# A change to a kernel

A Trainium2 kernel in Tile for eight cores. Each change is traced through the code before it is run; then its result is given, and at the end why.

## The inputs

From the reference program:

~~~python
kernel_name = 'mk_sandwich_d1_jaxref_r4_60825c'
~~~

The reference program's inputs, by name, type and shape, before any split over the cores:

~~~text
L0_attn_hidden_states: bfloat16 [4, 1024, 512]
L0_attn_Wq: bfloat16 [2048, 512]
L0_attn_bq: bfloat16 [2048]
L0_attn_Wk: bfloat16 [512, 512]
L0_attn_bk: bfloat16 [512]
L0_attn_Wv: bfloat16 [512, 512]
L0_attn_bv: bfloat16 [512]
L0_attn_Wo: bfloat16 [512, 2048]
L0_ffn_gate_w: bfloat16 [32, 512]
L0_ffn_bias_corr: bfloat16 [32]
L0_ffn_up_w: bfloat16 [32, 256, 512]
L0_ffn_down_w: bfloat16 [32, 512, 256]
L0_ffn_shared_up_w: bfloat16 [1024, 512]
L0_ffn_shared_down_w: bfloat16 [512, 1024]
~~~

## The kernel

This version passes the check below. Parts that the changes do not touch are left out, as marked.

~~~python
import contextlib
import numpy as np
import concourse.bass as bass
import concourse.tile as tile
from concourse import mybir
from concourse.libnrt import PhysicalAddress, get_dma_mask_from_physical, logical_to_physical_core_id
F = mybir.dt.float32
B = mybir.dt.bfloat16
U32 = mybir.dt.uint32
A = mybir.AluOpType
AF = mybir.ActivationFunctionType
X = mybir.AxisListType.X
PSUM = bass.MemoryType.PSUM
POOL = mybir.EngineType.Pool
GROUPS = [list(range(8))]
PAD = -(2.0 ** 99)
HIT = -(2.0 ** 100)
def input_shard_spec():
    c8 = ("core_a", "core_b", "hbm")
    return {
        "L0_attn_hidden_states": (("core_a", "core_b"), "hbm", None),
        "L0_attn_Wq": (c8, None),
        "L0_attn_Wo": (None, c8),
        "L0_ffn_up_w": (c8, None, None),
        "L0_ffn_down_w": (c8, None, None),
        "L0_ffn_shared_up_w": (c8, None),
        "L0_ffn_shared_down_w": (None, c8),
    }
def _phys(arm, rank):
    return logical_to_physical_core_id(arm.logical - arm.logical % 8 + rank)
def _mask(arm, src, dst):
    return get_dma_mask_from_physical(_phys(arm, src), _phys(arm, dst))
def _send(cc, arm, dst_rank, out_ap, in_ap, sem):
    pa = PhysicalAddress.from_phys(_phys(arm, dst_rank))
    cc.remote_dma(out_ap, in_ap, remote_sem=sem, pid=pa.pnc, routing_id=pa.rid,
                  dma_engine_mask=_mask(arm, arm.logical % 8, dst_rank))
def _constants():
# ... lines 38 to 45 left out
    c["iota"] = np.tile(np.arange(256)[None, :], (128, 1))
    c["row"] = 128 * rt[:, None]
    cb = np.concatenate([np.asarray(v, np.float32) for v in c.values()], 1)
    cols, off = {}, 0
    for k, v in c.items():
        cols[k] = (off, v.shape[1])
# ... lines 52 to 58 left out
        cols[k] = (off, v.shape[1])
        off += v.shape[1]
    return cb, cf, cols
def kernel(tc, ins, outs):
    import ml_dtypes
    nc = tc.nc
    V = nc.vector
# ... lines 66 to 71 left out
    xg = nc.dram_tensor("xg", [4096, 512], B)
    dense = nc.dram_tensor("dense", [4096 + 256, 512], B)
    with contextlib.ExitStack() as st:
        sb = st.enter_context(tc.tile_pool(name="sb", bufs=1))
        wk = st.enter_context(tc.tile_pool(name="wk", bufs=2))
        ps = st.enter_context(tc.tile_pool(name="ps", bufs=1, space=PSUM))
        def trp():
            return ps.tile([128, 8, 128], B, name="tr", tag="mm", bufs=4)
        def mmp(shape):
            return ps.tile(shape, F, name="mm", tag="mm", bufs=4)
        def pair(which):
            return ps.tile([128, 2, 512], F, name="pr" + which, tag="pr" + which)
        def after(dma, ins):
            tc.add_manual_dep(dma.ins, ins.ins.name,
                              mybir.DependencyInfo(mybir.DependencyClass.Sync, mybir.DependencyReason.DATA),
                              reason="the send takes the DMA engines first")
        def transpose8(blocks, dst, eng):
            tp = trp()
            for n, b_ in enumerate(blocks):
                nc.tensor.transpose(tp[:, n, :], b_, ident)
            n = len(blocks)
            if eng == "a":
                nc.scalar.copy(dst, tp[:, 0:n, :])
            else:
                V.tensor_copy(dst, tp[:, 0:n, :])
        nc.scalar.preload_act_table_set("natural_log_exp_and_others")
        x = sb.tile([128, 4, 512], B, name="x")
        cst = sb.tile([128, cb_.shape[1]], B, name="cst")
        csf = sb.tile([128, cf_.shape[1]], F, name="csf")
        early = sb.tile([128, 16384], B, name="early", tag="FIN")
        def part_of(o, cnt, pat=None, **kw):
            ap = early[:, o:o + cnt]
            return ap.rearrange(pat, **kw) if pat else ap
# ... lines 105 to 112 left out
        xT = part_of(14336, 2048, "p (t a f) -> p t a f", t=4, a=4)
        eun = sb.tile([128, 4, 2, 512], B, name="eun", tag="HS")
        edn = sb.tile([128, 4, 4, 256], B, name="edn", tag="YE")
# ... lines 116 to 121 left out
        gwn = sb.tile([32, 512], B, name="gwn")
# ... lines 123 to 125 left out
        brow = sb.tile([2, 1024], B, name="brow")
        nc.gpsimd.memset(brow[:, 0:512], 1.0)
        bqn = sb.tile([16, 128], B, name="bqn")
        gbr = sb.tile([1, 32], B, name="gbr")
# ... lines 130 to 137 left out
        zero = sb.tile([128, 544], B, name="zero")
        nc.gpsimd.memset(zero[:], 0.0)
        def C(name):
            o, n = ccol[name]
            return (csf if name in ("slot", "trash") else cst)[:, o:o + n]
        ident = C("ident")
        iota = C("iota")
        ones = sb.tile([128, 128], B, name="ones")
        V.memset(ones[:], 1.0)
        def const(v, name):
            t_ = sb.tile([128, 1], F, name=name)
            V.memset(t_[:], v)
            return t_
        eps5, eps6, neg1 = const(1e-5, "eps5"), const(1e-6, "eps6"), const(-1.0, "neg1")
        def ln_stats(src, name):
            s6 = wk.tile([128, 6], F, name=name + "6", tag="s6")
            V.bn_stats(s6[:], src)
            mv = wk.tile([128, 2], F, name=name + "mv", tag="mv")
            V.bn_aggr(mv[:], s6[:])
            rs = wk.tile([128, 1], F, name=name + "rs", tag="rs")
            nc.scalar.activation(rs[:], mv[:, 1:2], AF.Ln, bias=eps5[:])
            nc.scalar.activation(rs[:], rs[:], AF.Exp, scale=-0.5)
            return mv, rs
        xn = sb.tile([128, 4, 512], B, name="xn", tag="N")
        def ln1(t):
            mv, rs = ln_stats(x[:, t, :], f"l1{t}")
            V.tensor_scalar(xn[:, t, :], x[:, t, :], mv[:, 0:1], rs[:], A.subtract, A.mult)
            transpose8([xn[:, t, cc * 128:cc * 128 + 128] for cc in range(4)],
                       xnT[:, :, t * 128:t * 128 + 128], "a")
        big = sb.tile([128, 16384], B, name="big", tag="BIG")
        sqT = big[:, 0:8192].rearrange("p (h f) -> p h f", h=16)
        wqT = big[:, 8192:16384].rearrange("p (h c f) -> p h c f", h=16, c=4)
        for t in range(4):
            transpose8([x[:, t, cc * 128:cc * 128 + 128] for cc in range(4)], xT[:, t], "a")
        ln1(0)
        transpose8([wqn[:, h, cc * 128:cc * 128 + 128] for h in range(2) for cc in range(4)],
                   wqs.rearrange("p (h f) -> p h f", f=128), "v")
        wqd = big[:, 8192:16384].rearrange("p (r f) -> p r f", r=8)
        with tc.collective(replica_groups=GROUPS, shared_outs=[wqd], sems=1, stream="wq") as cc_:
            (s0,) = cc_.sems
            inc = cc_.remote_dma_broadcast_einops(wqd, wqs, remote_sem=s0, repeat="R p f -> S p R f")
            wq_sent = cc_.last_trigger
            cc_.wait_inc(s0, inc, acquire=[wqd])
        after(ld(out=eun[:], in_=i["ffn_up_w"].rearrange("e (h p) d -> p e h d", p=128)), wq_sent)
        after(ld(out=edn[:], in_=i["ffn_down_w"].rearrange("e (o p) h -> p e o h", p=128)), wq_sent)
# ... lines 183 to 190 left out
        for cc in range(4):
            nc.tensor.transpose(gwp[:, cc, 0:32], gwn[:, cc * 128:cc * 128 + 128], ident[0:32, 0:32])
        gwT = sb.tile([128, 4, 32], B, name="gwT")
# ... lines 194 to 196 left out
        bvb = sb.tile([128, 4, 128], F, name="bvb")
        nc.scalar.copy(bvb[:].rearrange("p g e -> p (g e)"), bvp[:])
        sk = sb.tile([128, 4, 512], B, name="sk", tag="S")
        vx = sb.tile([128, 4, 4, 129], B, name="vx", tag="T")
        nc.gpsimd.memset(vx[:, :, :, 128:129], 1.0)
        for t in range(4):
# ... lines 203 to 206 left out
            ek = wk.tile([128, 512], B, name="ek", tag="em")
# ... lines 208 to 213 left out
        kvs = sb.tile([128, 516], B, name="kvs")
# ... lines 215 to 224 left out
        kvr = sb.tile([128, 516], B, name="kvr")
        with tc.collective(replica_groups=GROUPS, shared_outs=[kvr[:]], sems=1, stream="kv") as cc_:
            (s0,) = cc_.sems
            for arm in tc.SwitchCoreId([POOL], n=128):
                r_ = arm.logical % 8
                _send(cc_, arm, r_ ^ 1, kvr[:], kvs[:], s0)
                cc_.wait_inc(s0, _mask(arm, r_ ^ 1, r_).bit_count(), acquire=[kvr[:]])
        wst = sb.tile([128, 8, 1152], B, name="wst", tag="WO")
        sst = sb.tile([128, 8, 1024], B, name="sst")
        wos = sb.tile([128, 1152], B, name="wos")
        sos = sb.tile([128, 1024], B, name="sos")
        wonp = sb.tile([128, 2, 4, 128], B, name="wonp")
# ... lines 237 to 252 left out
        with tc.collective(replica_groups=GROUPS, shared_outs=[wst[:]], sems=1, stream="wo") as cc_:
            (s0,) = cc_.sems
            inc = cc_.remote_dma_broadcast_einops(wst[:], wos[:], remote_sem=s0, repeat="R p f -> S p R f")
            cc_.wait_inc(s0, inc, acquire=[wst[:]])
        with tc.collective(replica_groups=GROUPS, shared_outs=[sst[:]], sems=1, stream="sh") as cc_:
            (s0,) = cc_.sems
            inc = cc_.remote_dma_broadcast_einops(sst[:], sos[:], remote_sem=s0, repeat="R p f -> S p R f")
            wo_sent = cc_.last_trigger
            cc_.wait_inc(s0, inc, acquire=[sst[:]])
        dflat = dense[:, :].rearrange("(a b) c -> a (b c)", b=34).rearrange("a (n f) -> a n f", n=32)
        for n in range(4):
            after(ld(out=dflat[:, 8 * n:8 * n + 8, :], in_=zero[:].unsqueeze(1).broadcast_to([128, 8, 544])), wo_sent)
        def woT(h):
            return wst[:, h // 2, (h % 2) * 512:(h % 2) * 512 + 512]
        def wg(h):
            return wst[:, h // 2, 1024 + (h % 2) * 64:1024 + (h % 2) * 64 + 64]
        def suT(hb, cc):
            return sst[:, hb, cc * 128:cc * 128 + 128]
        def sdT(hb):
            return sst[:, hb, 512:1024]
        bqp = trp()
        nc.tensor.transpose(bqp[:, 0, 0:16], bqn[:], ident[0:16, 0:16])
        bq = sb.tile([128, 16], F, name="bq")
        bq1 = sb.tile([128, 16], F, name="bq1")
        V.tensor_copy(bq[:], bqp[:, 0, 0:16])
        V.tensor_scalar(bq1[:], bq[:], 1.0, None, A.add)
        kv = sb.tile([128, 4, 129], B, name="kv")
        ksb = sb.tile([128, 4, 32], B, name="ksb")
        def qhead(h):
            qp = mmp([128, 512])
            for cc in range(4):
                nc.tensor.matmul(qp[:], lhsT=wqT[:, h, cc, :], rhs=xnT[:, cc, :], start=cc == 0, stop=cc == 3)
            eq = wk.tile([128, 512], B, name="eq", tag="eq", bufs=3)
            nc.scalar.activation(eq[:], qp[:], AF.Exp, bias=bq[:, h:h + 1])
            em = wk.tile([128, 512], B, name="em", tag="em")
            V.tensor_scalar(em[:], eq[:], 1.0, None, A.min)
            V.scalar_tensor_tensor(out=sqT[:, h, :], in0=qp[:], scalar=bq1[:, h:h + 1], in1=em[:], op0=A.add, op1=A.max)
        rr = {}
        def norm(j):
            np_ = pair("n")[:, 0, :]
            for q4 in range(4):
                nc.tensor.matmul(np_[32 * q4:32 * q4 + 32, :], lhsT=ksb[:, j // 2, :], rhs=sqT[:, 2 * j + q4 % 2, :],
                                 start=True, stop=True, tile_position=(0, 32 * q4))
            r = rr[j] = wk.tile([128, 512], F, name="r", tag="r")
            nc.scalar.activation(r[:], np_, AF.Ln, bias=eps6[:])
            nc.scalar.activation(r[:], r[:], AF.Exp, scale=-1.0)
        def attend(j):
            ap_ = pair("a")
            for a in range(2):
                for q4 in range(4):
                    c0 = 64 * a + 32 * (q4 // 2)
                    nc.tensor.matmul(ap_[32 * q4:32 * q4 + 32, a, :], lhsT=kv[:, j // 2, c0:c0 + 32], rhs=sqT[:, 2 * j + q4 % 2, :],
                                     start=True, stop=True, tile_position=(0, 32 * q4))
            V.tensor_tensor(sqT[:, 2 * j:2 * j + 2, :], ap_[:], rr[j][:].unsqueeze(1).broadcast_to([128, 2, 512]), A.mult)
        AHEAD = 1
        for j in range(8 + AHEAD + 1):
            if j == AHEAD:
                V.tensor_tensor(kv[:].rearrange("p g e -> p (g e)"), kvs[:], kvr[:], A.add)
                V.tensor_copy(ksb[:], kv[:, :, 128:129].broadcast_to([128, 4, 32]))
            if j < 8:
                qhead(2 * j)
                qhead(2 * j + 1)
            if AHEAD <= j < 8 + AHEAD:
                norm(j - AHEAD)
            if j > AHEAD:
                attend(j - AHEAD - 1)
        gbp = mmp([128, 2, 32])
        nc.tensor.matmul(gbp[:, 0, :], lhsT=ones[0:1, :], rhs=gbr[:], start=True, stop=True)
        for cc in range(4):
            nc.tensor.matmul(gbp[:, 1, :], lhsT=ones[:], rhs=gwT[:, cc, :], start=cc == 0, stop=cc == 3)
        gbg = sb.tile([128, 2, 32], F, name="gbg")
        V.tensor_copy(gbg[:], gbp[:])
        gb, gsum = gbg[:, 0, :], gbg[:, 1, :]
        lxp = mmp([128, 4, 32])
        lx = sb.tile([128, 4, 32], F, name="lx")
        for t in range(4):
            for cc in range(4):
                nc.tensor.matmul(lxp[:, t, :], lhsT=xT[:, t, cc, :], rhs=gwT[:, cc, :], start=cc == 0, stop=cc == 3)
        V.tensor_copy(lx[:], lxp[:])
        x1 = sb.tile([128, 4, 512], F, name="x1")
        x1n = sb.tile([128, 4, 512], B, name="x1n", tag="S")
        x1T = sb.tile([128, 4, 512], B, name="x1T", tag="T")
        mall = sb.tile([128, 32, 4], B, name="mall")
        wall = sb.tile([128, 32, 4], B, name="wall")
        gsp = sb.tile([128, 4, 12], F, name="gsp")
        mkp = sb.tile([128, 4, 36], F, name="mkp")
        m8 = sb.tile([128, 2, 4, 8], F, name="m8")
# ... lines 340 to 342 left out
        scp = sb.tile([128, 4, 33], F, name="scp")
        nc.gpsimd.memset(scp[:, :, 32:33], 1e-20)
        cs = sb.tile([128, 4], F, name="cs")
        xgp = xg[:, :].rearrange("(r t p) c -> t r p c", r=8, t=4)
        zps = {}
        def proj(t):
            zps[t] = pair("na"[t % 2])
            for h in range(16):
                at = sqT[:, h, t * 128:t * 128 + 128]
                nc.tensor.matmul(zps[t][:, 0, :], lhsT=at, rhs=woT(h), start=h == 0, stop=h == 15)
                last = nc.tensor.matmul(zps[t][:, 1, 0:64], lhsT=at, rhs=wg(h), start=h == 0, stop=h == 15)
            return last
        def norms(t):
            zp, lz = zps[t][:, 0, :], zps[t][:, 1, 0:64]
            u = x1[:, t, :]
            st_ = {}
            def stats(src, k):
                s6 = wk.tile([128, 6], F, name=f"s6{k}{t}", tag="s6")
                V.bn_stats(s6[:], src)
                yield
                mv = wk.tile([128, 2], F, name=f"mv{k}{t}", tag="mv" + k)
                V.bn_aggr(mv[:], s6[:])
                rs = wk.tile([128, 1], F, name=f"rs{k}{t}", tag="rs" + k)
                nc.scalar.activation(rs[:], mv[:, 1:2], AF.Ln, bias=eps5[:])
                nc.scalar.activation(rs[:], rs[:], AF.Exp, scale=-0.5)
                st_[k] = mv, rs
                yield
            yield from stats(zp, "a")
            mv, rs = st_["a"]
            V.scalar_tensor_tensor(out=u, in0=zp, scalar=rs[:], in1=x[:, t, :], op0=A.mult, op1=A.add)
            yield
            yield from stats(u, "b")
            mv2, rs2 = st_["b"]
            lg = wk.tile([128, 32], F, name="lg", tag="lg")
            V.scalar_tensor_tensor(out=lg[:], in0=lz[:, 0:32], scalar=rs[:], in1=lx[:, t, :], op0=A.mult, op1=A.add)
            yield
            V.scalar_tensor_tensor(out=lg[:], in0=lz[:, 32:64], scalar=rs[:], in1=lg[:], op0=A.mult, op1=A.add)
            yield
            V.scalar_tensor_tensor(out=lg[:], in0=gsum, scalar=mv2[:, 0:1], in1=lg[:], op0=A.mult, op1=A.subtract)
            nc.scalar.activation(exs[:, t, :], lg[:], AF.Exp, scale=rs2[:])
            yield
            nr = wk.tile([128, 1], F, name="nr", tag="nr")
            V.scalar_tensor_tensor(out=nr[:], in0=mv2[:, 0:1], scalar=-1.0, in1=rs2[:], op0=A.mult, op1=A.mult)
            nc.scalar.activation(x1n[:, t, :], u, AF.Identity, scale=rs2[:], bias=nr[:])
            yield
            V.tensor_tensor(cs[:, t:t + 1], mv[:, 0:1], rs[:], A.mult)
            yield
        def route(t0):
            tt = slice(t0, t0 + 2)
            ex = exs[:, tt, :]
            sc = scp[:, tt, 0:32]
            V.tensor_scalar(ex, ex, 1.0, None, A.add)
            yield
            V.reciprocal(sc, ex)
            yield
            scc = wk.tile([128, 2, 32], F, name="scc", tag="scc")
            V.tensor_tensor(scc[:], sc, gb.unsqueeze(1).broadcast_to([128, 2, 32]), A.add)
            yield
            v4 = scc[:].rearrange("p t (g k) -> p (t g) k", k=4)
            mx = wk.tile([128, 16, 2], F, name="mx", tag="mx")
            sm = wk.tile([128, 16, 2], F, name="sm", tag="sm")
            V.tensor_tensor(mx[:], v4[:, :, 0:2], v4[:, :, 2:4], A.max)
            V.tensor_tensor(sm[:], v4[:, :, 0:2], v4[:, :, 2:4], A.add)
            yield
            ga = wk.tile([128, 16], F, name="ga", tag="ga")
            gm = wk.tile([128, 16], F, name="gm", tag="gm")
            V.tensor_tensor(ga[:], mx[:, :, 0], mx[:, :, 1], A.add)
            V.tensor_tensor(gm[:], sm[:, :, 0], sm[:, :, 1], A.max)
            yield
            V.tensor_tensor(gsp[:, tt, 0:8], ga[:].rearrange("p (t g) -> p t g", g=8), gm[:].rearrange("p (t g) -> p t g", g=8), A.max)
            yield
            for t in (t0, t0 + 1):
                V.max(m8[:, 0, t, :], gsp[:, t, :])
            yield
            V.memset(m8[:, 0, tt, 4:8], PAD)
            yield
            gr = wk.tile([128, 2, 12], F, name="gr", tag="gr")
            for t in (t0, t0 + 1):
                V.match_replace(gr[:, t - t0, :], m8[:, 0, t, :], gsp[:, t, :], HIT)
            yield
            for t in (t0, t0 + 1):
                V.scalar_tensor_tensor(out=mkp[:, t, 0:32].rearrange("p (g k) -> p g k", k=4),
                                       in0=gr[:, t - t0, 0:8].unsqueeze(2).broadcast_to([128, 8, 4]), scalar=HIT,
                                       in1=v4[:, 8 * (t - t0):8 * (t - t0) + 8], op0=A.is_equal, op1=A.mult)
            yield
            for t in (t0, t0 + 1):
                V.max(m8[:, 1, t, :], mkp[:, t, :])
            yield
            V.memset(m8[:, 1, tt, 4:8], PAD)
            yield
            mr = wk.tile([128, 2, 36], F, name="mr", tag="mr")
            for t in (t0, t0 + 1):
                V.match_replace(mr[:, t - t0, :], m8[:, 1, t, :], mkp[:, t, :], HIT)
            yield
            w = wk.tile([128, 2, 33], F, name="w", tag="w")
            ss = wk.tile([128, 2, 2], F, name="ss", tag="ss")
            for t in (t0, t0 + 1):
                V.scalar_tensor_tensor(out=w[:, t - t0, :], in0=mr[:, t - t0, 0:33], scalar=HIT, in1=scp[:, t, :],
                                       op0=A.is_equal, op1=A.mult, accum_out=ss[:, t - t0, 0:1])
            V.tensor_scalar(mall[:, :, tt], mr[:, :, 0:32].rearrange("p t e -> p e t"), HIT, None, A.is_equal)
            yield
            V.reciprocal(ss[:, :, 1], ss[:, :, 0])
            yield
            V.scalar_tensor_tensor(out=wall[:, :, tt].rearrange("p e t -> p t e"), in0=w[:, :, 0:32], scalar=2.5,
                                   in1=ss[:, :, 1:2].broadcast_to([128, 2, 32]), op0=A.mult, op1=A.mult)
            yield
        def together(*gens):
            gens = list(gens)
            while gens:
                for g in list(gens):
                    if next(g, gens) is gens:
                        gens.remove(g)
        def spread(cc_, a):
            inc = cc_.remote_dma_broadcast_einops(xgp[a], x1n[:, a, :], remote_sem=cc_.sems[a], repeat="R p f -> S R p f", exact_deps=True)
            cc_.wait_inc(cc_.sems[a], inc, acquire=[xgp[a]])
        exs = sb.tile([128, 4, 32], F, name="exs")
        euT = sb.tile([128, 4, 2, 4, 128], B, name="euT")
        edT = sb.tile([128, 4, 2, 512], B, name="edT")
        xx = sb.tile([128, 8192], B, name="xx", tag="WO")
        xe = xx[:, 0:4096].rearrange("p (s f) -> p s f", s=8)
        xeT = xx[:, 4096:8192].rearrange("p (e c f) -> p e c f", e=4, c=4)
        hs = sb.tile([128, 8, 512], B, name="hs", tag="HS")
        def blocks(n):
            e = n // 2
            tp = trp()
            if n % 2 == 0:
                src = [eun[:, e, hb, cc * 128:cc * 128 + 128] for hb in range(2) for cc in range(4)]
                dst = euT[:, e, :, :, :].rearrange("p h c f -> p (h c) f")
            else:
                src = [edn[:, e, ob, hb * 128:hb * 128 + 128] for hb in range(2) for ob in range(4)]
                dst = edT[:, e, :, :].rearrange("p h (o f) -> p (h o) f", f=128)
            for k, b_ in enumerate(src):
                nc.tensor.transpose(tp[:, k, :], b_, ident)
            return lambda: nc.scalar.copy(dst, tp[:])
        def share_up(hb):
            up = mmp([128, 512])
            for cc in range(4):
                nc.tensor.matmul(up[:], lhsT=suT(hb, cc), rhs=x1T[:, cc, :], start=cc == 0, stop=cc == 3)
            def done():
                rl = wk.tile([128, 512], B, name="rl2", tag="em")
                nc.scalar.activation(rl[:], up[:], AF.Relu)
                V.scalar_tensor_tensor(out=hs[:, hb, :], in0=up[:], scalar=0.0, in1=rl[:], op0=A.max, op1=A.mult)
            return done
        st.enter_context(tc.manual_schedule(engines={mybir.EngineType.PE, mybir.EngineType.Activation, mybir.EngineType.DVE, POOL}))
        with tc.collective(replica_groups=GROUPS, shared_outs=[xg[:, :]], sems=4, stream="xg") as cc_:
            proj(0)
            proj(1)
            together(norms(0))
            spread(cc_, 0)
            proj(2)
            together(norms(1))
            spread(cc_, 1)
            r01 = route(0)
            for _ in range(7):
                next(r01)
            proj(3)
            together(norms(2), r01)
            spread(cc_, 2)
            cp_ = [blocks(n) for n in range(4)]
            together(norms(3))
            spread(cc_, 3)
        r23 = route(2)
        for n in range(4):
            cp_[n]()
            if n < 2:
                cp_.append(blocks(4 + n))
        together(r23)
        cwp = mmp([128, 2, 128])
        nc.tensor.matmul(cwp[:, 0, :], lhsT=mall[:].rearrange("p e t -> p (e t)"), rhs=C("tri"), start=True, stop=True)
        nc.tensor.matmul(cwp[:, 1, :], lhsT=wall[:].rearrange("p e t -> p (e t)"), rhs=ident, start=True, stop=True)
        cw = sb.tile([128, 2, 128], B, name="cw")
        V.tensor_copy(cw[:], cwp[:])
        win = sb.tile([128, 2, 128], B, name="win")
        with tc.collective(replica_groups=GROUPS, shared_outs=[win[:]], sems=1, stream="wt") as cc_:
            (s0,) = cc_.sems
            inc = cc_.remote_dma_broadcast_einops(win[:].rearrange("p a f -> p (a f)"), cw[:].rearrange("p a f -> p (a f)"), remote_sem=s0,
                                                  rearrange="R (S e t) f -> S (e R t) f", sizes=dict(e=4, t=4))
            cc_.wait_inc(s0, inc, acquire=[win[:]])
        for n in range(4, 6):
            cp_[n]()
        for n in range(6, 8):
            blocks(n)()
        cin, wsl = win[:, 0, :], win[:, 1, :]
        cpp = mmp([128, 2])
        nc.tensor.matmul(cpp[:, 0:1], lhsT=C("pre"), rhs=cin[:, 127:128], start=True, stop=True)
        nc.tensor.matmul(cpp[:, 1:2], lhsT=C("inc"), rhs=cin[:, 127:128], start=True, stop=True)
        cpi = sb.tile([128, 2], F, name="cpi")
        V.tensor_copy(cpi[:], cpp[:])
        oa = sb.tile([128, 256], B, name="oa")
        oh = sb.tile([128, 256], B, name="oh")
        cpb = sb.tile([128, 128], B, name="cpb")
        nc.scalar.activation(cpb[:], ones[:], AF.Copy, scale=cpi[:, 0:1])
        V.tensor_scalar(oa[:], iota, cpi[:, 1:2], None, A.is_ge)
        V.scalar_tensor_tensor(out=oh[:], in0=iota, scalar=cpi[:, 0:1], in1=oa[:], op0=A.is_ge, op1=A.subtract)
        for t in range(4):
            transpose8([x1n[:, t, cc * 128:cc * 128 + 128] for cc in range(4)], x1T[:, :, t * 128:t * 128 + 128], "a")
        il = sb.tile([128, 8], F, name="il")
        gidx = sb.tile([128, 8], U32, name="gidx")
        def ohs(s):
            e, hf = s // 2, s % 2
            return oh[32 * e:32 * e + 32, hf * 128:hf * 128 + 128], slice(32 * e, 32 * e + 32)
        part = sb.tile([128, 4, 8, 512], B, name="part", tag="BIG")
        dv = dense[0:4096, :].rearrange("(s t p) c -> t s p c", s=8, t=4)
        rs_block = contextlib.ExitStack()
        rs = rs_block.enter_context(tc.collective(replica_groups=GROUPS, shared_outs=[part[:]], sems=4, stream="rs"))
        for e in range(4):
            gp = mmp([128, 2, 129])
            for hf in range(2):
                l_, pr = ohs(2 * e + hf)
                tp_ = (pr.start, 0)
                nc.tensor.matmul(gp[:, hf, 0:128], lhsT=l_, rhs=cin[pr, :], start=True, stop=False, tile_position=tp_)
                nc.tensor.matmul(gp[:, hf, 0:128], lhsT=l_, rhs=cpb[pr, :], start=False, stop=True, tile_position=tp_)
                nc.tensor.matmul(gp[:, hf, 128:129], lhsT=l_, rhs=C("row")[pr, :], start=True, stop=True, tile_position=tp_)
            for hf in range(2):
                s = 2 * e + hf
                j1 = wk.tile([128, 128], B, name="j1", tag="j1")
                V.tensor_scalar(j1[:], gp[:, hf, 0:128], C("slot")[:, hf:hf + 1], 0.0, A.is_le, A.add, accum_out=il[:, s:s + 1])
            s2 = slice(2 * e, 2 * e + 2)
            V.tensor_tensor(gidx[:, s2], il[:, s2], gp[:, :, 128], A.add)
            for s in (2 * e, 2 * e + 1):
                nc.gpsimd.indirect_dma_start(out=xe[:, s, :], out_offset=None, in_=xg[:, :],
                                             in_offset=bass.IndirectOffsetOnAxis(ap=gidx[:, s:s + 1], axis=0))
        gqs = [pair("n"), pair("a")]
        def gq(s):
            return gqs[s // 4][:, s // 2 % 2, s % 2 * 128:s % 2 * 128 + 128]
        for s in range(8):
            l_, pr = ohs(s)
            nc.tensor.matmul(gq(s), lhsT=l_, rhs=wsl[pr, :], start=True, stop=True, tile_position=(pr.start, 0))
        sup = [share_up(0), share_up(1)]
        ws = sb.tile([128, 8], F, name="ws")
        inv = sb.tile([128, 8], F, name="inv")
        sidx = sb.tile([128, 8], U32, name="sidx")
        def weights(e):
            for s in (2 * e, 2 * e + 1):
                j2 = wk.tile([128, 128], F, name="j2", tag="j2")
                V.scalar_tensor_tensor(out=j2[:], in0=iota[:, 0:128], scalar=il[:, s:s + 1], in1=gq(s), op0=A.is_equal, op1=A.mult, accum_out=ws[:, s:s + 1])
        ht = sb.tile([128, 4, 2, 256], B, name="ht", tag="N")
        ye = sb.tile([128, 8, 512], B, name="ye", tag="YE")
        def fetch(e):
            for hf in range(2):
                transpose8([xe[:, e * 2 + hf, cc * 128:cc * 128 + 128] for cc in range(4)],
                           xeT[:, e, :, hf * 128:hf * 128 + 128], "va"[hf])
        def up_e(e):
            hp = mmp([128, 2, 256])
            for hb in range(2):
                for cc in range(4):
                    nc.tensor.matmul(hp[:, hb, :], lhsT=euT[:, e, hb, cc, :], rhs=xeT[:, e, cc, :], start=cc == 0, stop=cc == 3)
            rl = wk.tile([128, 2, 256], B, name="rl", tag="em")
            nc.scalar.activation(rl[:], hp[:], AF.Relu)
            V.scalar_tensor_tensor(out=ht[:, e, :, :], in0=hp[:], scalar=0.0, in1=rl[:], op0=A.max, op1=A.mult)
        def down_e(e):
            yp = pair("na"[e % 2])
            first = None
            for hf in range(2):
                s = e * 2 + hf
                for hb in range(2):
                    nc.tensor.matmul(yp[:, hf, :], lhsT=ht[:, e, hb, hf * 128:hf * 128 + 128], rhs=edT[:, e, hb, :], start=hb == 0, stop=hb == 1)
            for hf in range(2):
                s = e * 2 + hf
                if hf:
                    V.tensor_scalar(ye[:, s, :], yp[:, hf, :], ws[:, s:s + 1], None, A.mult)
                else:
                    nc.scalar.activation(ye[:, s, :], yp[:, hf, :], AF.Copy, scale=ws[:, s:s + 1])
                sc_ = nc.gpsimd.indirect_dma_start(out=dense[:, :], out_offset=bass.IndirectOffsetOnAxis(ap=sidx[:, s:s + 1], axis=0),
                                                   in_=ye[:, s, :], in_offset=None, compute_op=A.add)
                if hf:
                    tc.declare_no_dep(sc_.ins, first.ins, reason="the two halves of an expert hold different tokens")
                first = sc_
        for e in range(4):
            weights(e)
        V.tensor_scalar(inv[:], il[:], 128.0, None, A.is_ge)
        V.tensor_tensor(inv[:], inv[:], C("trash"), A.mult)
        V.tensor_tensor(sidx[:], inv[:], gidx[:], A.add)
        sup[0]()
        sup[1]()
        fetch(0)
        sup = share_up(2)
        up_e(0)
        sup()
        fetch(1)
        sup = share_up(3)
        up_e(1)
        sup()
        fetch(2)
        down_e(0)
        up_e(2)
        fetch(3)
        down_e(1)
        up_e(3)
        down_e(2)
        sup = share_up(4)
        down_e(3)
        sup()
        for hb in range(5, 8):
            share_up(hb)()
        sps = []
        def share_down(t):
            sps.append(mmp([128, 512])[:])
            for hb in range(8):
                nc.tensor.matmul(sps[t], lhsT=hs[:, hb, t * 128:t * 128 + 128], rhs=sdT(hb), start=hb == 0, stop=False)
        share_down(0)
        share_down(1)
        for a in range(4):
            inc = rs.remote_dma_broadcast_einops(part[:, a], dv[a], remote_sem=rs.sems[a], rearrange="R S p f -> S p R f")
            rs.wait_inc(rs.sems[a], inc, acquire=[part[:, a]])
        rs_block.close()
        fin = early[:].rearrange("p (r f) -> p r f", r=8)
        ov = out.rearrange("b s c -> (b s) c").rearrange("(r t p) c -> t p r c", t=4, p=128)
        with tc.collective(replica_groups=GROUPS, shared_outs=[fin[:, 1:8, :]], sems=4, stream="out") as cc_:
            for t in range(4):
                if 0 < t < 3:
                    share_down(t + 1)
                sp = sps[t]
                for r_ in range(8):
                    nc.tensor.matmul(sp, lhsT=ident, rhs=part[:, t, r_, :], start=False, stop=r_ == 7)
                mv, rs = ln_stats(sp, f"l4{t}")
                nm = wk.tile([128, 1], F, name="nm", tag="nm")
                V.tensor_tensor(nm[:], mv[:, 0:1], rs[:], A.mult)
                zz = wk.tile([128, 512], F, name="zz", tag="r")
                V.scalar_tensor_tensor(out=zz[:], in0=sp, scalar=rs[:], in1=x1[:, t, :], op0=A.mult, op1=A.add)
                V.scalar_tensor_tensor(out=nm[:], in0=nm[:], scalar=-1.0, in1=cs[:, t:t + 1], op0=A.mult, op1=A.subtract)
                cols = slice(t * 512, t * 512 + 512)
                nc.scalar.activation(fin[:, 0, cols], zz[:], AF.Identity, bias=nm[:])
                for arm in tc.SwitchCoreId([POOL], n=128):
                    r_ = arm.logical % 8
                    if r_:
                        _send(cc_, arm, 0, fin[:, r_, cols], fin[:, 0, cols], cc_.sems[t])
                    else:
                        if t == 0:
                            cc_.wait_entry_barrier(synchronizes=[fin[:, 1:8, :]])
                        cc_.wait_inc(cc_.sems[t], sum(_mask(arm, k, 0).bit_count() for k in range(1, 8)), acquire=[fin[:, 1:8, cols]])
                nc.sync.dma_start(out=ov[t], in_=fin[:, :, cols])
~~~

## The check

Each version is built for the chip and then run in the instruction-level simulator with its race detector on. The run must end, and the outputs must be finite and agree with the reference within bounds. A version can fail by a data race, a semaphore race, a deadlock, NaN or inf, wrong values, a read of memory that it has not written, or a refusal by the build. The simulator fills memory that was never written with NaN and refuses most reads of bytes that still belong to an earlier tile. Tile gives a tile its slot at its first write; tiles of one tag take their slots in the order in which the code first writes them, while other ready work may be reordered; a deadlock over slots is found when the kernel is built.

## Change 1, to the kernel above

~~~diff
--- before.py
+++ after.py
@@ -148,19 +148,21 @@
             t_ = sb.tile([128, 1], F, name=name)
             V.memset(t_[:], v)
             return t_
-        eps5, eps6, neg1 = const(1e-5, "eps5"), const(1e-6, "eps6"), const(-1.0, "neg1")
-        def ln_stats(src, name):
+        eps5, eps6, neg1, one = const(1e-5, "eps5"), const(1e-6, "eps6"), const(-1.0, "neg1"), const(1.0, "one")
+        def ln_stats(src, name, mv=None):
             s6 = wk.tile([128, 6], F, name=name + "6", tag="s6")
             V.bn_stats(s6[:], src)
-            mv = wk.tile([128, 2], F, name=name + "mv", tag="mv")
-            V.bn_aggr(mv[:], s6[:])
+            if mv is None:
+                mv = wk.tile([128, 2], F, name=name + "mv", tag="mv")[:]
+            V.bn_aggr(mv, s6[:])
             rs = wk.tile([128, 1], F, name=name + "rs", tag="rs")
             nc.scalar.activation(rs[:], mv[:, 1:2], AF.Ln, bias=eps5[:])
             nc.scalar.activation(rs[:], rs[:], AF.Exp, scale=-0.5)
             return mv, rs
         xn = sb.tile([128, 4, 512], B, name="xn", tag="N")
+        mvx = sb.tile([128, 4, 2], F, name="mvx")
         def ln1(t):
-            mv, rs = ln_stats(x[:, t, :], f"l1{t}")
+            mv, rs = ln_stats(x[:, t, :], f"l1{t}", mvx[:, t, :])
             V.tensor_scalar(xn[:, t, :], x[:, t, :], mv[:, 0:1], rs[:], A.subtract, A.mult)
             transpose8([xn[:, t, cc * 128:cc * 128 + 128] for cc in range(4)],
                        xnT[:, :, t * 128:t * 128 + 128], "a")
@@ -304,6 +306,30 @@
                     nc.tensor.matmul(ap_[32 * q4:32 * q4 + 32, a, :], lhsT=kv[:, j // 2, c0:c0 + 32], rhs=sqT[:, 2 * j + q4 % 2, :],
                                      start=True, stop=True, tile_position=(0, 32 * q4))
             V.tensor_tensor(sqT[:, 2 * j:2 * j + 2, :], ap_[:], rr[j][:].unsqueeze(1).broadcast_to([128, 2, 512]), A.mult)
+        zps = {}
+        def proj(t, heads=range(16)):
+            if t not in zps:
+                zps[t] = (mmp([128, 512])[:], mmp([128, 64])[:]) if t == 0 else (lambda q: (q[:, 0, :], q[:, 1, 0:64]))(pair("na"[t % 2]))
+            z, lz = zps[t]
+            for h in heads:
+                at = sqT[:, h, t * 128:t * 128 + 128]
+                nc.tensor.matmul(z, lhsT=at, rhs=woT(h), start=h == 0, stop=h == 15)
+                nc.tensor.matmul(lz, lhsT=at, rhs=wg(h), start=h == 0, stop=h == 15)
+        gbg = sb.tile([128, 2, 32], F, name="gbg")
+        gb, ngs = gbg[:, 0, :], gbg[:, 1, :]
+        lx = sb.tile([128, 4, 32], F, name="lx")
+        def gate_terms():
+            gbp = mmp([128, 2, 32])
+            nc.tensor.matmul(gbp[:, 0, :], lhsT=ones[0:1, :], rhs=gbr[:], start=True, stop=True)
+            for cc in range(4):
+                nc.tensor.matmul(gbp[:, 1, :], lhsT=ones[:], rhs=gwT[:, cc, :], start=cc == 0, stop=cc == 3)
+            V.tensor_copy(gb, gbp[:, 0, :])
+            V.tensor_scalar(ngs, gbp[:, 1, :], -1.0, None, A.mult)
+            lxp = mmp([128, 4, 32])
+            for t in range(4):
+                for cc in range(4):
+                    nc.tensor.matmul(lxp[:, t, :], lhsT=xT[:, t, cc, :], rhs=gwT[:, cc, :], start=cc == 0, stop=cc == 3)
+            V.tensor_copy(lx[:], lxp[:])
         AHEAD = 1
         for j in range(8 + AHEAD + 1):
             if j == AHEAD:
@@ -312,23 +338,15 @@
             if j < 8:
                 qhead(2 * j)
                 qhead(2 * j + 1)
+            if j == 8:
+                proj(0, range(0, 6))
+            if j == 9:
+                gate_terms()
+                proj(0, range(6, 14))
             if AHEAD <= j < 8 + AHEAD:
                 norm(j - AHEAD)
             if j > AHEAD:
                 attend(j - AHEAD - 1)
-        gbp = mmp([128, 2, 32])
-        nc.tensor.matmul(gbp[:, 0, :], lhsT=ones[0:1, :], rhs=gbr[:], start=True, stop=True)
-        for cc in range(4):
-            nc.tensor.matmul(gbp[:, 1, :], lhsT=ones[:], rhs=gwT[:, cc, :], start=cc == 0, stop=cc == 3)
-        gbg = sb.tile([128, 2, 32], F, name="gbg")
-        V.tensor_copy(gbg[:], gbp[:])
-        gb, gsum = gbg[:, 0, :], gbg[:, 1, :]
-        lxp = mmp([128, 4, 32])
-        lx = sb.tile([128, 4, 32], F, name="lx")
-        for t in range(4):
-            for cc in range(4):
-                nc.tensor.matmul(lxp[:, t, :], lhsT=xT[:, t, cc, :], rhs=gwT[:, cc, :], start=cc == 0, stop=cc == 3)
-        V.tensor_copy(lx[:], lxp[:])
         x1 = sb.tile([128, 4, 512], F, name="x1")
         x1n = sb.tile([128, 4, 512], B, name="x1n", tag="S")
         x1T = sb.tile([128, 4, 512], B, name="x1T", tag="T")
@@ -344,57 +362,46 @@
         nc.gpsimd.memset(scp[:, :, 32:33], 1e-20)
         cs = sb.tile([128, 4], F, name="cs")
         xgp = xg[:, :].rearrange("(r t p) c -> t r p c", r=8, t=4)
-        zps = {}
-        def proj(t):
-            zps[t] = pair("na"[t % 2])
-            for h in range(16):
-                at = sqT[:, h, t * 128:t * 128 + 128]
-                nc.tensor.matmul(zps[t][:, 0, :], lhsT=at, rhs=woT(h), start=h == 0, stop=h == 15)
-                last = nc.tensor.matmul(zps[t][:, 1, 0:64], lhsT=at, rhs=wg(h), start=h == 0, stop=h == 15)
-            return last
         def norms(t):
-            zp, lz = zps[t][:, 0, :], zps[t][:, 1, 0:64]
+            zp, lz = zps[t]
             u = x1[:, t, :]
-            st_ = {}
-            def stats(src, k):
-                s6 = wk.tile([128, 6], F, name=f"s6{k}{t}", tag="s6")
-                V.bn_stats(s6[:], src)
-                yield
-                mv = wk.tile([128, 2], F, name=f"mv{k}{t}", tag="mv" + k)
-                V.bn_aggr(mv[:], s6[:])
-                rs = wk.tile([128, 1], F, name=f"rs{k}{t}", tag="rs" + k)
-                nc.scalar.activation(rs[:], mv[:, 1:2], AF.Ln, bias=eps5[:])
-                nc.scalar.activation(rs[:], rs[:], AF.Exp, scale=-0.5)
-                st_[k] = mv, rs
-                yield
-            yield from stats(zp, "a")
-            mv, rs = st_["a"]
+            s6 = wk.tile([128, 6], F, name=f"s6{t}", tag="s6")
+            V.bn_stats(s6[:], zp)
+            yield
+            mv = wk.tile([128, 2], F, name=f"mv{t}", tag="mva")
+            V.bn_aggr(mv[:], s6[:])
+            rs = wk.tile([128, 1], F, name=f"rsa{t}", tag="rsa")
+            nc.scalar.activation(rs[:], mv[:, 1:2], AF.Ln, bias=eps5[:])
+            nc.scalar.activation(rs[:], rs[:], AF.Exp, scale=-0.5)
+            yield
             V.scalar_tensor_tensor(out=u, in0=zp, scalar=rs[:], in1=x[:, t, :], op0=A.mult, op1=A.add)
-            yield
-            yield from stats(u, "b")
-            mv2, rs2 = st_["b"]
+            V.tensor_tensor(cs[:, t:t + 1], mv[:, 0:1], rs[:], A.mult)
+            yield
+            nmu = wk.tile([128, 1], F, name="nmu", tag="nmu")
+            V.scalar_tensor_tensor(out=nmu[:], in0=cs[:, t:t + 1], scalar=-1.0, in1=mvx[:, t, 0:1], op0=A.mult, op1=A.subtract)
+            sq = wk.tile([128, 512], B, name="sq", tag="eq", bufs=3)
+            rs2 = wk.tile([128, 1], F, name=f"rsb{t}", tag="rsb")
+            nc.scalar.activation(sq[:], u, AF.Square, bias=nmu[:], accum_out=rs2[:])
+            nc.scalar.activation(rs2[:], rs2[:], AF.Ln, scale=1.0 / 512, bias=eps5[:])
+            nc.scalar.activation(rs2[:], rs2[:], AF.Exp, scale=-0.5)
             lg = wk.tile([128, 32], F, name="lg", tag="lg")
             V.scalar_tensor_tensor(out=lg[:], in0=lz[:, 0:32], scalar=rs[:], in1=lx[:, t, :], op0=A.mult, op1=A.add)
             yield
             V.scalar_tensor_tensor(out=lg[:], in0=lz[:, 32:64], scalar=rs[:], in1=lg[:], op0=A.mult, op1=A.add)
             yield
-            V.scalar_tensor_tensor(out=lg[:], in0=gsum, scalar=mv2[:, 0:1], in1=lg[:], op0=A.mult, op1=A.subtract)
-            nc.scalar.activation(exs[:, t, :], lg[:], AF.Exp, scale=rs2[:])
+            V.scalar_tensor_tensor(out=lg[:], in0=ngs, scalar=nmu[:], in1=lg[:], op0=A.mult, op1=A.subtract)
+            sc = scp[:, t, 0:32]
+            nc.scalar.activation(sc, lg[:], AF.Exp, scale=rs2[:])
+            nc.scalar.activation(sc, sc, AF.Ln, bias=one[:])
+            nc.scalar.activation(sc, sc, AF.Exp, scale=-1.0)
             yield
             nr = wk.tile([128, 1], F, name="nr", tag="nr")
-            V.scalar_tensor_tensor(out=nr[:], in0=mv2[:, 0:1], scalar=-1.0, in1=rs2[:], op0=A.mult, op1=A.mult)
+            V.tensor_tensor(nr[:], nmu[:], rs2[:], A.mult)
             nc.scalar.activation(x1n[:, t, :], u, AF.Identity, scale=rs2[:], bias=nr[:])
-            yield
-            V.tensor_tensor(cs[:, t:t + 1], mv[:, 0:1], rs[:], A.mult)
             yield
         def route(t0):
             tt = slice(t0, t0 + 2)
-            ex = exs[:, tt, :]
             sc = scp[:, tt, 0:32]
-            V.tensor_scalar(ex, ex, 1.0, None, A.add)
-            yield
-            V.reciprocal(sc, ex)
-            yield
             scc = wk.tile([128, 2, 32], F, name="scc", tag="scc")
             V.tensor_tensor(scc[:], sc, gb.unsqueeze(1).broadcast_to([128, 2, 32]), A.add)
             yield
@@ -455,7 +462,6 @@
         def spread(cc_, a):
             inc = cc_.remote_dma_broadcast_einops(xgp[a], x1n[:, a, :], remote_sem=cc_.sems[a], repeat="R p f -> S R p f", exact_deps=True)
             cc_.wait_inc(cc_.sems[a], inc, acquire=[xgp[a]])
-        exs = sb.tile([128, 4, 32], F, name="exs")
         euT = sb.tile([128, 4, 2, 4, 128], B, name="euT")
         edT = sb.tile([128, 4, 2, 512], B, name="edT")
         xx = sb.tile([128, 8192], B, name="xx", tag="WO")
@@ -485,7 +491,7 @@
             return done
         st.enter_context(tc.manual_schedule(engines={mybir.EngineType.PE, mybir.EngineType.Activation, mybir.EngineType.DVE, POOL}))
         with tc.collective(replica_groups=GROUPS, shared_outs=[xg[:, :]], sems=4, stream="xg") as cc_:
-            proj(0)
+            proj(0, range(14, 16))
             proj(1)
             together(norms(0))
             spread(cc_, 0)
@@ -493,7 +499,7 @@
             together(norms(1))
             spread(cc_, 1)
             r01 = route(0)
-            for _ in range(7):
+            for _ in range(6):
                 next(r01)
             proj(3)
             together(norms(2), r01)
@@ -518,10 +524,6 @@
             inc = cc_.remote_dma_broadcast_einops(win[:].rearrange("p a f -> p (a f)"), cw[:].rearrange("p a f -> p (a f)"), remote_sem=s0,
                                                   rearrange="R (S e t) f -> S (e R t) f", sizes=dict(e=4, t=4))
             cc_.wait_inc(s0, inc, acquire=[win[:]])
-        for n in range(4, 6):
-            cp_[n]()
-        for n in range(6, 8):
-            blocks(n)()
         cin, wsl = win[:, 0, :], win[:, 1, :]
         cpp = mmp([128, 2])
         nc.tensor.matmul(cpp[:, 0:1], lhsT=C("pre"), rhs=cin[:, 127:128], start=True, stop=True)
@@ -534,8 +536,8 @@
         nc.scalar.activation(cpb[:], ones[:], AF.Copy, scale=cpi[:, 0:1])
         V.tensor_scalar(oa[:], iota, cpi[:, 1:2], None, A.is_ge)
         V.scalar_tensor_tensor(out=oh[:], in0=iota, scalar=cpi[:, 0:1], in1=oa[:], op0=A.is_ge, op1=A.subtract)
-        for t in range(4):
-            transpose8([x1n[:, t, cc * 128:cc * 128 + 128] for cc in range(4)], x1T[:, :, t * 128:t * 128 + 128], "a")
+        for n in range(4, 6):
+            cp_[n]()
         il = sb.tile([128, 8], F, name="il")
         gidx = sb.tile([128, 8], U32, name="gidx")
         def ohs(s):
@@ -543,8 +545,9 @@
             return oh[32 * e:32 * e + 32, hf * 128:hf * 128 + 128], slice(32 * e, 32 * e + 32)
         part = sb.tile([128, 4, 8, 512], B, name="part", tag="BIG")
         dv = dense[0:4096, :].rearrange("(s t p) c -> t s p c", s=8, t=4)
+        fin = early[:].rearrange("p (r f) -> p r f", r=8)
         rs_block = contextlib.ExitStack()
-        rs = rs_block.enter_context(tc.collective(replica_groups=GROUPS, shared_outs=[part[:]], sems=4, stream="rs"))
+        rs = rs_block.enter_context(tc.collective(replica_groups=GROUPS, shared_outs=[part[:], fin[:, 1:8, :]], sems=8, stream="rs"))
         for e in range(4):
             gp = mmp([128, 2, 129])
             for hf in range(2):
@@ -568,6 +571,10 @@
         for s in range(8):
             l_, pr = ohs(s)
             nc.tensor.matmul(gq(s), lhsT=l_, rhs=wsl[pr, :], start=True, stop=True, tile_position=(pr.start, 0))
+        for n in range(6, 8):
+            blocks(n)()
+        for t in range(4):
+            transpose8([x1n[:, t, cc * 128:cc * 128 + 128] for cc in range(4)], x1T[:, :, t * 128:t * 128 + 128], "a")
         sup = [share_up(0), share_up(1)]
         ws = sb.tile([128, 8], F, name="ws")
         inv = sb.tile([128, 8], F, name="inv")
@@ -613,62 +620,60 @@
         V.tensor_scalar(inv[:], il[:], 128.0, None, A.is_ge)
         V.tensor_tensor(inv[:], inv[:], C("trash"), A.mult)
         V.tensor_tensor(sidx[:], inv[:], gidx[:], A.add)
+        fetch(0)
         sup[0]()
         sup[1]()
-        fetch(0)
         sup = share_up(2)
         up_e(0)
         sup()
         fetch(1)
+        down_e(0)
+        up_e(1)
         sup = share_up(3)
-        up_e(1)
+        fetch(2)
+        down_e(1)
         sup()
-        fetch(2)
-        down_e(0)
         up_e(2)
+        sup = share_up(4)
         fetch(3)
-        down_e(1)
+        down_e(2)
+        sup()
         up_e(3)
-        down_e(2)
-        sup = share_up(4)
+        sup = share_up(5)
         down_e(3)
         sup()
-        for hb in range(5, 8):
+        for hb in range(6, 8):
             share_up(hb)()
         sps = []
         def share_down(t):
             sps.append(mmp([128, 512])[:])
             for hb in range(8):
                 nc.tensor.matmul(sps[t], lhsT=hs[:, hb, t * 128:t * 128 + 128], rhs=sdT(hb), start=hb == 0, stop=False)
-        share_down(0)
-        share_down(1)
+        for t in range(4):
+            share_down(t)
         for a in range(4):
             inc = rs.remote_dma_broadcast_einops(part[:, a], dv[a], remote_sem=rs.sems[a], rearrange="R S p f -> S p R f")
             rs.wait_inc(rs.sems[a], inc, acquire=[part[:, a]])
+        ov = out.rearrange("b s c -> (b s) c").rearrange("(r t p) c -> t p r c", t=4, p=128)
+        for t in range(4):
+            sp = sps[t]
+            for r_ in range(8):
+                nc.tensor.matmul(sp, lhsT=ident, rhs=part[:, t, r_, :], start=False, stop=r_ == 7)
+            mv, rsf = ln_stats(sp, f"l4{t}")
+            nm = wk.tile([128, 1], F, name="nm", tag="nm")
+            V.tensor_tensor(nm[:], mv[:, 0:1], rsf[:], A.mult)
+            zz = wk.tile([128, 512], F, name="zz", tag="r")
+            V.scalar_tensor_tensor(out=zz[:], in0=sp, scalar=rsf[:], in1=x1[:, t, :], op0=A.mult, op1=A.add)
+            V.scalar_tensor_tensor(out=nm[:], in0=nm[:], scalar=-1.0, in1=cs[:, t:t + 1], op0=A.mult, op1=A.subtract)
+            cols = slice(t * 512, t * 512 + 512)
+            nc.scalar.activation(fin[:, 0, cols], zz[:], AF.Identity, bias=nm[:])
+            for arm in tc.SwitchCoreId([POOL], n=128):
+                r_ = arm.logical % 8
+                if r_:
+                    _send(rs, arm, 0, fin[:, r_, cols], fin[:, 0, cols], rs.sems[t])
+                else:
+                    if t == 0:
+                        rs.wait_entry_barrier(synchronizes=[fin[:, 1:8, :]])
+                    rs.wait_inc(rs.sems[t], sum(_mask(arm, k, 0).bit_count() for k in range(1, 8)), acquire=[fin[:, 1:8, cols]])
+            nc.sync.dma_start(out=ov[t], in_=fin[:, :, cols])
         rs_block.close()
-        fin = early[:].rearrange("p (r f) -> p r f", r=8)
-        ov = out.rearrange("b s c -> (b s) c").rearrange("(r t p) c -> t p r c", t=4, p=128)
-        with tc.collective(replica_groups=GROUPS, shared_outs=[fin[:, 1:8, :]], sems=4, stream="out") as cc_:
-            for t in range(4):
-                if 0 < t < 3:
-                    share_down(t + 1)
-                sp = sps[t]
-                for r_ in range(8):
-                    nc.tensor.matmul(sp, lhsT=ident, rhs=part[:, t, r_, :], start=False, stop=r_ == 7)
-                mv, rs = ln_stats(sp, f"l4{t}")
-                nm = wk.tile([128, 1], F, name="nm", tag="nm")
-                V.tensor_tensor(nm[:], mv[:, 0:1], rs[:], A.mult)
-                zz = wk.tile([128, 512], F, name="zz", tag="r")
-                V.scalar_tensor_tensor(out=zz[:], in0=sp, scalar=rs[:], in1=x1[:, t, :], op0=A.mult, op1=A.add)
-                V.scalar_tensor_tensor(out=nm[:], in0=nm[:], scalar=-1.0, in1=cs[:, t:t + 1], op0=A.mult, op1=A.subtract)
-                cols = slice(t * 512, t * 512 + 512)
-                nc.scalar.activation(fin[:, 0, cols], zz[:], AF.Identity, bias=nm[:])
-                for arm in tc.SwitchCoreId([POOL], n=128):
-                    r_ = arm.logical % 8
-                    if r_:
-                        _send(cc_, arm, 0, fin[:, r_, cols], fin[:, 0, cols], cc_.sems[t])
-                    else:
-                        if t == 0:
-                            cc_.wait_entry_barrier(synchronizes=[fin[:, 1:8, :]])
-                        cc_.wait_inc(cc_.sems[t], sum(_mask(arm, k, 0).bit_count() for k in range(1, 8)), acquire=[fin[:, 1:8, cols]])
-                nc.sync.dma_start(out=ov[t], in_=fin[:, :, cols])
~~~

### Trace

1. The hunks in order.
- `const(1.0, "one")` adds a [128,1] fp32 constant. `ln_stats` takes an optional `mv`, and `mvx` [128,4,2] fp32 keeps the layer-1 statistics.
- `proj` moves up. Token tile 0 uses two `mm` tiles, and the others use `pair("a")`, `pair("n")`, `pair("a")`. `gate_terms` wraps the gbp and lxp code. Both are called inside the j loop, `proj` at j = 8 and 9 and `gate_terms` at j = 9.
- `norms` gets its second variance from an ACT Square with `accum_out`, and the sigmoid becomes Exp, Ln, Exp into `scp`. `route` loses two yields, and `exs` goes.
- `proj(0, range(14, 16))` remains in the xg collective; the loop of `next` goes from 7 to 6.
- The copies of blocks 4 to 7 and the x1T transposes move later.
- `rs` now shares `part` and `fin[:, 1:8, :]`, with `sems=8`. The "out" collective is removed.
- The expert order is rearranged, and all four `share_down` calls precede the broadcasts.
- The final loop sends and waits with `rs.sems[t]`, then closes `rs_block`.

2. Are `sqT` heads ready for the early `proj(0)`? `attend(j - AHEAD - 1)` is `attend(j-2)`, covering heads 2(j-2) and 2(j-2)+1. At j = 8, before `attend(6)`, calls 0 to 5 have been written, so heads 0 to 11 are final; heads 0 to 5 are read. At j = 9, `attend(6)` has made heads 12 and 13 final, and heads 6 to 13 are read. Heads 14 and 15 come after `attend(7)`. Every head is final before its read, and `wst` is acquired earlier by `cc_.wait_inc(s0, inc, acquire=[wst[:]])`.

3. Do the PSUM tiles fit? Pairs n and a take 2 banks each, and `mm` has 4 buffers, so all 8 banks are claimed. From j = 8 `proj(0)` holds two `mm` banks. At j = 9 `gate_terms` takes gbp and lxp in the other two, both evacuated by VectorE copies. The z and lz accumulation groups are in different banks, so `start` at h = 0 clears neither group's bits for the other, which is the bank rule of the Trainium skill's "PSUM — Partial Sum Buffer". No further `mm` tile is needed until `blocks(0)`, after `norms(0)` has read z and lz.

4. Do later `mm` holders cycle? Blocks 0 to 3 hold four; `cp_[0]()` precedes `blocks(4)` and `cp_[1]()` precedes `blocks(5)`. After `cp_[3]()`, blocks 4 and 5 hold two, with cwp and cpp as the other two. `cp_[4]` and `cp_[5]` now run before the first gp, and their source tiles are already written, so they wait on nothing later. `sup` holds two tiles through `fetch(0)`, which uses the other two and copies each at once. Inside the expert loop one `sup` is held while fetch and up_e use three. At the end four `share_down` tiles hold all four buffers; the final loop allocates no PSUM. No cycle appears.

5. Are pairs n and a free for `down_e`? gq occupies them and is read by `weights(e)`, four calls written before `down_e(0)`. `down_e(0)` therefore takes n after its readers.

6. Is the new arithmetic right? u = zp·rs + x, whose mean is mean(zp)·rs + mean(x). `cs` is the first term and is now written before its use. `nmu` = −cs − mvx, the negative mean. Square with bias `nmu` sums (u−mean)², and Ln with `scale=1.0 / 512, bias=eps5` gives the log of variance plus epsilon. `lg` = ngs·nmu − lg equals gsum·mean − lg, as formerly. Exp, then Ln with bias 1, then Exp scaled −1 gives 1/(1+e). `mvx[:, t, :]` is written by `ln1(t)`; only the call `ln1(0)` is printed, the others falling in omitted lines. The `scp` column 32 memset stands. The values agree.

7. Do six `next` steps in place of seven matter? Both earlier versions merely start the route generator; `together(norms(2), r01)` finishes it, and its inputs come from norms 0 and 1. It alters interleaving alone.

8. Is `fin` free when written? It aliases `early`, whose last printed reader is xT in `gate_terms`, long before. It is in the rs collective's shared outs, so the remote writes fall under that collective's entry. How the builder treats a second `wait_entry_barrier` in a collective that already broadcast is not printed, and nothing is concluded from it.

9. What does each semaphore count now? The broadcast loop uses `remote_sem=rs.sems[a]` and `rs.wait_inc(rs.sems[a], inc, acquire=[part[:, a]])` for a = 0 to 3. The final loop uses `_send(rs, arm, 0, fin[:, r_, cols], fin[:, 0, cols], rs.sems[t])`, t = 0 to 3. With `sems=8` there are indices 4 to 7, and nothing names them. On core 0, then, sems[0] receives both the part-0 increments of eight broadcasters and the fin-0 increments of seven senders. The former "out" collective had its own four.

10. Can a fin increment reach core 0 before its part wait has passed? For t = 0, core 3 must have part 0 from all cores before its sum, ACT write and send. That shows that core 5's data reached core 3. It does not show that core 5's data reached core 0: one broadcast is several remote writes with separate destinations, and the skill's "DMA: Bandwidth & Descriptors" says nothing orders DMAs across the engines. Core 0 may still lack core 5's share of part 0 while core 3's fin-0 increments arrive on sems[0]. The count can then satisfy `rs.wait_inc(rs.sems[0], inc, ...)` with part 0 incomplete.

11. Does something hold the senders back? On core 0 the later `wait_entry_barrier` is queued after the part waits, but it is an action of core 0's own queue in the `else` arm; the sender's arm has `_send` alone. A sender's prior entry into rs was for its first broadcast, which precedes part delivery. No printed line makes core k's fin send follow core 0's part wait. The same page warns that in-flight transfers sharing one semaphore can pass a wait early. The middle trip t = 2 repeats this on sems[2], and the last, t = 3, on sems[3].

12. Weighing: the dataflow, PSUM rotation and arithmetic close. The fault is the reuse of sems 0 to 3 by two unordered groups of increments on core 0. The missing order is in the program on every schedule, so a race detector should meet it; stale `part` data or wrong sums would follow only on some timings. The expected failure is a semaphore race at the reduce-scatter waits.

Verdict before the run: it fails with a semaphore race (chance of passing: 5 in 100).

### Result

The version failed with a semaphore race.

~~~text
concourse.bass_interp.WorkerRaceCondition: Worker process crashed during simulation: 1 (exit code 1)
Worker 1 raised bass_rust.SemaphoreRace: core 5 (I-1887) increments semaphore 102:collective_1_88 from 32 to 40 and is ordered neither after PE (I-5996)'s wait for it >= 32 nor after core 6 (I-1854) (incremented it to 18), core 5 (I-1854) (incremented it to 20), core 0 (I-1854) (incremented it to 22), core 1 (I-1854) (incremented it to 24), core 7 (I-1854) (incremented it to 26), core 4 (I-1854) (incremented it to 28), core 2 (I-1854) (incremented it to 30), core 3 (I-1854) (incremented it to 32), which that wait counted: on hardware it may land first and be what that wait saw instead.
~~~

## Trying a fix

Steps 9 and 10 found it. PE (I-5996) waits for semaphore 102 at 32, the eight broadcasters' I-1854 counting 18 to 32; core 5's I-1887 adds 8, to 40, matching a fin `_send` on `rs.sems[t]`. Use unused slots 4 to 7, in both send and wait.

~~~diff
--- before.py
+++ after.py
@@ -671,9 +671,9 @@
                 r_ = arm.logical % 8
                 if r_:
-                    _send(rs, arm, 0, fin[:, r_, cols], fin[:, 0, cols], rs.sems[t])
+                    _send(rs, arm, 0, fin[:, r_, cols], fin[:, 0, cols], rs.sems[4 + t])
                 else:
                     if t == 0:
                         rs.wait_entry_barrier(synchronizes=[fin[:, 1:8, :]])
-                    rs.wait_inc(rs.sems[t], sum(_mask(arm, k, 0).bit_count() for k in range(1, 8)), acquire=[fin[:, 1:8, cols]])
+                    rs.wait_inc(rs.sems[4 + t], sum(_mask(arm, k, 0).bit_count() for k in range(1, 8)), acquire=[fin[:, 1:8, cols]])
             nc.sync.dma_start(out=ov[t], in_=fin[:, :, cols])
         rs_block.close()
~~~

Slots 0 to 3 then gain only the broadcast counts and slots 4 to 7 only the fin counts, so no fin increment can stand in for a missing part increment. Slot 4 + t reaches 7 at most, inside `sems=8`, and no semaphore is added. The remaining risk is what the race hid: the shared entry covering `fin`, the second `wait_entry_barrier`, or the new arithmetic. The build already accepted the barrier, which favours a pass. Chance of passing: 88 in 100.

The patched version passed the check.

The pass confirms that slots of their own for the `fin` counts remove the race; the patched version was not run on a chip. It cures the fault, adds no ordering, and gives up no part of the change. That I-1887 is a `fin` send remains a reading of the message, which prints no source line. The run shows the merged entry and the new arithmetic within the check's bounds, though no hunk was tested alone.

## Why change 1 failed

The rule, from the message: a remote increment must be ordered after the wait it could satisfy, or after the increments which that wait counted. A sender of `fin` for tile t has its own `part[:, t]` complete, which orders nothing about the other cores' deliveries to rank 0, and a default `wait_inc` executes nothing, so it holds back no peer. The starting kernel gave the `fin` sends the "out" collective's own `sems=4`.

A chip is at risk too: the message says that the increment "may land first" on hardware, and the Trainium skill's "DMA: Bandwidth & Descriptors" reports stale data on trn2 when in-flight DMAs shared a semaphore. Harm from this kernel was not run.

The trace in hindsight. The trace's verdict was right, and steps 9 and 10 decided it.

Step 11 is false in "is queued after the part waits": a default `wait_inc` executes nothing on a queue. The wait sits on the reader, which the message names as an instruction of PE. The finding survives, since no ordering rested on that.

Step 8's doubt about the second `wait_entry_barrier` is settled for the simulator: the patched version keeps it and passes. Steps 6 and 8 touch left-out lines; neither carries the verdict. The runs showed no second fault.

To carry over. When two collectives are merged into one, list which semaphore index each send and each wait uses, and check that a later phase's remote increments on an index with an earlier count are ordered after the wait for that count, or after the increments which that wait counts. If neither order holds, give the later phase an index of its own.
